# A change to a kernel

A Trainium2 kernel in Tile for eight cores. Each change is traced through the code before it is run; then its result is given, and at the end why.

## The inputs

From the reference program:

~~~python
kernel_name = 'mk_adj_resnorm_d4_adj_r2_918bee'
~~~

The reference program's inputs, by name, type and shape, before any split over the cores:

~~~text
x: bfloat16 [32, 256, 128]
adj: bfloat16 [32, 256, 256]
L0_gnn_W_t: bfloat16 [128, 128]
L0_gnn_b_t: bfloat16 [128]
L0_gnn_W_h: bfloat16 [128, 128]
L0_gnn_theta: bfloat16 [128, 128]
L1_gnn_eps: bfloat16 [1]
L1_gnn_W1: bfloat16 [128, 256]
L1_gnn_b1: bfloat16 [256]
L1_gnn_W2: bfloat16 [256, 128]
L1_gnn_b2: bfloat16 [128]
L2_gnn_w_se: bfloat16 [3, 128]
L2_gnn_b_se: bfloat16 [3]
L2_gnn_conv1_w: bfloat16 [128, 128, 1]
L2_gnn_bn1_g: bfloat16 [128]
L2_gnn_bn1_b: bfloat16 [128]
L2_gnn_bn1_m: bfloat16 [128]
L2_gnn_bn1_v: bfloat16 [128]
L2_gnn_conv2_w: bfloat16 [128, 128, 17]
L2_gnn_bn2_g: bfloat16 [128]
L2_gnn_bn2_b: bfloat16 [128]
L2_gnn_bn2_m: bfloat16 [128]
L2_gnn_bn2_v: bfloat16 [128]
L2_gnn_w_msg: bfloat16 [128, 128]
L2_gnn_b_msg: bfloat16 [128]
L2_gnn_w_ih: bfloat16 [384, 256]
L2_gnn_b_ih: bfloat16 [384]
L2_gnn_w_hh: bfloat16 [384, 128]
L2_gnn_b_hh: bfloat16 [384]
L3_gnn_W_q: bfloat16 [128, 128]
L3_gnn_W_k: bfloat16 [128, 128]
L3_gnn_W_v: bfloat16 [128, 128]
L3_gnn_W_e: bfloat16 [8, 1]
L3_gnn_W_o: bfloat16 [128, 128]
~~~

## The kernel

This version passes the check below.

~~~python
import ml_dtypes
import numpy as np
from concourse import bass, mybir
from concourse.libnrt import ArmIdentity
from concourse.replica_groups import get_dma_mask_from_physical
BF = mybir.dt.bfloat16
F32 = mybir.dt.float32
ACT = mybir.ActivationFunctionType
ALU = mybir.AluOpType
AX = mybir.AxisListType
NBAT = 4
NB = 1
NG = NBAT // NB
W = NB * 256
NBLK = NB * 2
NEG = -1.0e30
LIMIT = 1.0e24
BOUND = 86.0
BURST = 0
WARM = (18, 28, 256)
def input_shard_spec():
    c = ("core_a", "core_b", "hbm")
    spec = {"x": (c, None, None), "adj": (c, None, None)}
    for nme in ("L2_gnn_conv1_w", "L2_gnn_conv2_w"):
        spec[nme] = (c, None, None)
    for nme in ("L2_gnn_w_msg", "L2_gnn_w_ih", "L2_gnn_w_hh", "L3_gnn_W_q", "L3_gnn_W_k", "L3_gnn_W_v"):
        spec[nme] = (c, None)
    return spec
def _consts():
    bf = ml_dtypes.bfloat16
    eye = np.eye(128, dtype=np.float32)
    C = eye - 1.0 / 128
    J = np.full((128, 128), 1.0 / 128, np.float32)
    I3 = 3.0 * eye
    I2 = np.zeros((128, 2, 64), np.float32)
    for k in range(128):
        I2[k, :, k % 64] = 1.0
    pm = np.zeros((128, 2), np.float32)
    for k in range(128):
        pm[k, (k // 16) % 2] = 1.0
    blk = np.kron(np.eye(8, dtype=np.float32), np.ones((16, 16), np.float32))
    big = np.concatenate([eye, C, J, I3, I2.reshape(128, 128), pm, blk], axis=1)
    return big.astype(bf)
def kernel(tc, ins, outs):
    nc = tc.nc
    out = outs[0]
    from contextlib import ExitStack
    es = ExitStack()
    with es:
        const = es.enter_context(tc.tile_pool(name="const", bufs=1))
        wk = es.enter_context(tc.tile_pool(name="wk", bufs=4))
        wk2 = es.enter_context(tc.tile_pool(name="wk2", bufs=1))
        ps = es.enter_context(tc.tile_pool(name="ps", bufs=4, space=bass.MemoryType.PSUM))
        pS = es.enter_context(tc.tile_pool(name="pS", bufs=4, space=bass.MemoryType.PSUM))
        def ct(shape, dt, name):
            return const.tile(shape, dt, name=name, tag=name)
        turn = {"n": 0, "mix": True, "t": -1}
        def psum(name="p", dt=F32, big=None):
            n = 512 if dt == F32 else 1024
            if big is None:
                turn["n"] += 1
                big = turn["mix"] and turn["n"] % 8 < 4
            t = pS.tile([128, n], dt, name=name, tag="S") if big else ps.tile([128, n], dt, name=name, tag="p")
            if dt == F32 and WARM[0] <= turn["t"] < WARM[1]:
                filler(t, WARM[2])
            return t
        def filler(t, n):
            nc.tensor.matmul(t[:, 0:n], ones[:, 0:128], ones[:, 0:n], start=True, stop=True, skip_group_check=True)
        mm = nc.tensor.matmul
        keep = tc.keep_in_program_order
        cst = ct([128, 770], BF, "cst")
        cdram = nc.inline_tensor(_consts(), name="cst_table")
        x_sb = ct([128, NBAT, 2, 128], BF, "x_sb")
        adj_sb = ct([128, NBAT, 512], BF, "adj_sb")
        xr = ins["x"][:, :, :].rearrange("b (p q) d -> p b q d", q=2)
        ar = ins["adj"][:, :, :].rearrange("b (p q) m -> p b (q m)", q=2)
        w_h = ct([128, 128], BF, "w_h")
        w_t = ct([128, 128], BF, "w_t")
        theta = ct([128, 128], BF, "theta")
        btc = ct([128, 1], BF, "btc")
        ld = nc.sync.dma_start
        ldA = nc.scalar.dma_start
        ld(out=adj_sb[:, 0:1], in_=ar[:, 0:1])
        ldA(out=cst[:], in_=cdram[:])
        ldA(out=x_sb[:, 0:2], in_=xr[:, 0:2])
        ld(out=w_t[:], in_=ins["L0_gnn_W_t"][:, :])
        ld(out=theta[:], in_=ins["L0_gnn_theta"][:, :])
        ld(out=adj_sb[:, 1:2], in_=ar[:, 1:2])
        ld(out=w_h[:], in_=ins["L0_gnn_W_h"][:, :])
        ld(out=x_sb[:, 2:4], in_=xr[:, 2:4])
        ld(out=adj_sb[:, 2:4], in_=ar[:, 2:4])
        nc.gpsimd.dma_start(out=btc[:], in_=ins["L0_gnn_b_t"][:].rearrange("(d o) -> d o", o=1))
        every = [ct([128, 8, 256], BF, "every%d" % g) for g in range(NG)]
        chk = ct([128, NBAT], BF, "chk")
        chk1 = ct([1, NBAT], BF, "chk1")
        chk8 = ct([1, 8, NBAT], BF, "chk8")
        okt = ct([1, 1], mybir.dt.int32, "okt")
        ones = ct([128, 256], BF, "ones")
        nc.vector.memset(ones[:], 1.0)
        if BURST:
            wp = psum("warm")
            for _ in range(BURST):
                filler(wp, 256)
        mhalf = ct([128, NBAT * 2], F32, "mhalf")
        nc.vector.memset(mhalf[:], -0.5)
        warm = ct([128, 1], F32, "warm")
        nc.scalar.activation(out=warm[:], in_=mhalf[:, 0:1], func=ACT.Exp)
        VR = {}
        rows = ct([32, 128], BF, "rows")
        nc.vector.memset(rows[:], 0.0)
        order = [
            ("L1_gnn_b1", 2), ("L1_gnn_b2", 1),
            ("L2_gnn_bn1_g", 1), ("L2_gnn_bn2_g", 1), ("L2_gnn_bn1_b", 1), ("L2_gnn_bn2_b", 1),
            ("L2_gnn_bn1_m", 1), ("L2_gnn_bn2_m", 1), ("L2_gnn_bn1_v", 1), ("L2_gnn_bn2_v", 1),
            ("L2_gnn_b_ih", 3), ("L2_gnn_b_hh", 3),
        ]
        r = 0
        vec_dmas = []
        for nme, k in order:
            VR[nme] = r
            vec_dmas.append((rows[r:r + k, :], ins[nme][:].rearrange("(k d) -> k d", d=128)))
            r += k
        VR["w_se"] = r
        vec_dmas.append((rows[r:r + 3, :], ins["L2_gnn_w_se"][:, :]))
        w1 = ct([128, 256], BF, "w1")
        w2 = ct([128, 2, 128], BF, "w2")
        eps_b = ct([128, 1], BF, "eps_b")
        c2w = ct([16, 128, 17], BF, "c2w")
        wstk = ct([128, 128], BF, "wstk")
        wih = ct([48, 256], BF, "wih")
        wo = ct([128, 128], BF, "wo")
        we = ct([128, 8], BF, "we")
        bmsg = ct([128, 128], BF, "bmsg")
        nc.vector.memset(bmsg[:], 0.0)
        ld(out=c2w[:], in_=ins["L2_gnn_conv2_w"][:, :, :])
        for k, nme in enumerate(("L2_gnn_conv1_w", "L2_gnn_w_msg", "L3_gnn_W_q", "L3_gnn_W_k", "L3_gnn_W_v")):
            src = ins[nme][:, :, :].rearrange("o i k -> o (i k)") if k == 0 else ins[nme][:, :]
            ld(out=wstk[k * 16:(k + 1) * 16, :], in_=src)
        for o_, i_ in vec_dmas[:2]:
            ld(out=o_, in_=i_)
        ld(out=w2[:], in_=ins["L1_gnn_W2"][:, :].rearrange("(k p) d -> p k d", p=128))
        ld(out=w1[:], in_=ins["L1_gnn_W1"][:, :])
        ld(out=eps_b[:], in_=ins["L1_gnn_eps"][:].rearrange("(o k) -> o k", o=1).broadcast_to([128, 1]))
        for o_, i_ in vec_dmas[2:]:
            ld(out=o_, in_=i_)
        nc.gpsimd.dma_start(out=wstk[80:128, :], in_=ins["L2_gnn_w_hh"][:, :])
        nc.gpsimd.dma_start(out=wih[:], in_=ins["L2_gnn_w_ih"][:, :])
        ld(out=bmsg[0:1, :], in_=ins["L2_gnn_b_msg"][:].rearrange("(o d) -> o d", o=1))
        ld(out=wo[:], in_=ins["L3_gnn_W_o"][:, :])
        ld(out=we[:], in_=ins["L3_gnn_W_e"][:, :].rearrange("h o -> o h").broadcast_to([128, 8]))
        ident = cst[:, 0:128]
        Cc = cst[:, 128:256]
        Jm = cst[:, 256:384]
        I3 = cst[:, 384:512]
        I2 = cst[:, 512:640]
        pmb = cst[:, 640:642]
        blk = cst[:, 642:770]
        h1p = ct([128, NBAT, 272], BF, "h1p")
        nc.vector.memset(h1p[:, :, 0:8], 0.0)
        nc.vector.memset(h1p[:, :, 264:272], 0.0)
        BDv = ct([128, NBAT, 4, 4, 34], BF, "BDv")
        U = ct([128, NBAT * 2, 96], BF, "U")
        nc.vector.memset(U[:], 0.0)
        nc.vector.memset(U[:, :, 11:13], 1.0)
        nc.vector.memset(U[:, :, 41:43], 1.0)
        nc.vector.memset(BDv[:], 0.0)
        nc.vector.memset(BDv[0:64, :, :, :, 16:17], 1.0)
        nc.vector.memset(BDv[64:128, :, :, :, 33:34], 1.0)
        pm = ct([128, 2], F32, "pm")
        nc.vector.tensor_copy(out=pm[:], in_=pmb)
        adjT = ct([128, NBAT, 2, 256], BF, "adjT")
        mskT = ct([128, NBAT, 2, 256], BF, "mskT")
        AM = ct([128, NBAT, 2, 2, 256], BF, "AM")
        xT = ct([128, NBAT * 256], BF, "xT")
        def rsq(dst, src, eps, t=None):
            n = dst.shape[1]
            if t is None:
                t = wk.tile([128, n], F32, name="rq", tag="rq")[:]
            nc.vector.tensor_scalar(out=t, in0=src, scalar1=eps, scalar2=None, op0=ALU.add)
            nc.gpsimd.tensor_tensor(out=dst, in0=t, in1=mhalf[:, 0:n], op=ALU.pow)
        normb = ct([128, NBAT * 2], BF, "normb")
        degs = ct([128, NBAT * 2], F32, "degs")
        xs = ct([128, NBAT * 2, 128], BF, "xs")
        def prep(g):
            b0 = g * NB
            for b in range(b0, b0 + NB):
                tp = psum("adjt", BF)
                for qm in range(2):
                    for qn in range(2):
                        o = (qm * 2 + qn) * 128
                        nc.tensor.transpose(
                            tp[:, o:o + 128],
                            adj_sb[:, b, qn * 256:(qn + 1) * 256].rearrange("p (m q) -> p q m", q=2)[:, qm, :],
                            ident)
                (nc.vector.tensor_copy if b < 2 else nc.scalar.copy)(
                    out=adjT[:, b].rearrange("p q n -> p (q n)"), in_=tp[:, 0:512])
            tp = psum("xt", BF)
            for k in range(NBLK):
                nc.tensor.transpose(tp[:, k * 128:(k + 1) * 128], x_sb[:, b0 + k // 2, k % 2, :], ident)
            nc.scalar.copy(out=xT[:, b0 * 256:b0 * 256 + W], in_=tp[:, 0:W])
            yield
            dp = psum("deg")
            for k in range(NBLK):
                for q in range(2):
                    mm(dp[:, k:k + 1], adjT[:, b0 + k // 2, q, (k % 2) * 128:(k % 2 + 1) * 128], ones[:, 0:1],
                       start=q == 0, stop=q == 1)
            rsq(normb[:, b0 * 2:b0 * 2 + NBLK], dp[:, 0:NBLK], 1e-6, degs[:, b0 * 2:b0 * 2 + NBLK])
            yield
        def prep_mask():
            keep(nc.vector.tensor_scalar(
                out=mskT[:], in0=adjT[:], scalar1=0.0, scalar2=NEG, op0=ALU.is_equal, op1=ALU.mult))
            for h in range(2):
                nc.sync.dma_start(out=AM[0:64, :, :, h, :], in_=adjT[h * 64:(h + 1) * 64])
                nc.sync.dma_start(out=AM[64:128, :, :, h, :], in_=mskT[h * 64:(h + 1) * 64])
        cols = ct([128, 32], F32, "cols")
        hb = ct([128, 8], F32, "hb")
        w_hn = ct([128, 128], BF, "w_hn")
        w2c = ct([128, 2, 128], BF, "w2c")
        I1 = ct([128, 128], BF, "I1")
        b2c = ct([128, 1], F32, "b2c")
        def prep_w0():
            nc.vector.tensor_scalar(out=hb[:, 0:1], in0=btc[:], scalar1=0.5, scalar2=None, op0=ALU.mult)
            nc.vector.tensor_scalar(out=w_hn[:], in0=w_h[:], scalar1=-1.0, scalar2=None, op0=ALU.mult)
        def col(nme, k=0):
            c = VR[nme] + k
            return cols[:, c:c + 1]
        def prep_w1():
            tp = psum("vt", BF)
            nc.tensor.transpose(tp[:, 0:32], rows[:], ident[0:32, 0:32])
            nc.vector.tensor_copy(out=cols[:], in_=tp[:, 0:32])
            sm = wk.tile([128, 2], F32, name="sm", tag="sm")
            keep(nc.vector.tensor_reduce(out=sm[:], in_=w2[:], axis=AX.X, op=ALU.add))
            nc.vector.tensor_scalar(out=sm[:], in0=sm[:], scalar1=1.0 / 128, scalar2=None, op0=ALU.mult)
            for k in range(2):
                nc.vector.tensor_scalar(out=w2c[:, k, :], in0=w2[:, k, :], scalar1=sm[:, k:k + 1], scalar2=None, op0=ALU.subtract)
            e1 = wk.tile([128, 1], F32, name="e1", tag="e1")
            keep(nc.vector.tensor_scalar(out=e1[:], in0=eps_b[:], scalar1=1.0, scalar2=None, op0=ALU.add))
            nc.vector.tensor_scalar(out=I1[:], in0=ident, scalar1=e1[:], scalar2=None, op0=ALU.mult)
            b2b = wk.tile([128, 1], BF, name="b2b", tag="b2b")
            nc.vector.tensor_copy(out=b2b[:], in_=col("L1_gnn_b2"))
            p = psum("b2")
            mm(p[:, 0:1], Cc, b2b[:], start=True, stop=True)
            nc.vector.tensor_copy(out=b2c[:], in_=p[:, 0:1])
        bnv = ct([128, 4], F32, "bnv")
        loc = ct([128, 496], BF, "loc")
        rcv = ct([128, 8, 496], BF, "rcv")
        allA = ct([128, 22, 8, 16], BF, "allA")
        allB = ct([128, 3, 8, 48], BF, "allB")
        wA = [allA[:, k].rearrange("p r o -> p (r o)") for k in range(22)]
        wB = [allB[:, k].rearrange("p r o -> p (r o)") for k in range(3)]
        c2T, c1T, wmT, wkT, wvT = wA[0:17], wA[17], wA[18], wA[20], wA[21]
        wiT = [[wB[1 + c][:, g * 128:(g + 1) * 128] for g in range(3)] for c in range(2)]
        whT = [wB[0][:, g * 128:(g + 1) * 128] for g in range(2)]
        whn = ct([128, 128], BF, "whn")
        seT = ct([128, 3], BF, "seT")
        gb = ct([128, 4], F32, "gb")
        def prep_w2a():
            g_, b_, m_, v_ = (cols[:, VR["L2_gnn_bn1_" + z]:VR["L2_gnn_bn1_" + z] + 2] for z in "gbmv")
            rs = wk.tile([128, 2], F32, name="rs", tag="rs")
            rsq(rs[:], v_, 1e-5)
            nc.vector.tensor_tensor(out=bnv[:, 0:2], in0=rs[:], in1=g_, op=ALU.mult)
            t = wk.tile([128, 2], F32, name="rt", tag="rt")
            nc.vector.tensor_tensor(out=t[:], in0=m_, in1=bnv[:, 0:2], op=ALU.mult)
            nc.vector.tensor_tensor(out=bnv[:, 2:4], in0=b_, in1=t[:], op=ALU.subtract)
            nc.vector.tensor_copy(out=seT[:], in_=cols[:, VR["w_se"]:VR["w_se"] + 3])
            bi, bh = VR["L2_gnn_b_ih"], VR["L2_gnn_b_hh"]
            t = wk.tile([128, 2], F32, name="gt", tag="gt")
            nc.vector.tensor_tensor(out=t[:], in0=cols[:, bi:bi + 2], in1=cols[:, bh:bh + 2], op=ALU.add)
            nc.vector.tensor_scalar(out=gb[:, 0:2], in0=t[:], scalar1=0.5, scalar2=None, op0=ALU.mult)
            nc.vector.tensor_scalar(out=gb[:, 3:4], in0=cols[:, bh + 2:bh + 3], scalar1=0.5, scalar2=None, op0=ALU.mult)
            nc.vector.tensor_tensor(out=gb[:, 2:3], in0=cols[:, bi + 2:bi + 3], in1=gb[:, 3:4], op=ALU.add)
        def spread():
            cc = link["cc"]
            tp = psum("wt", BF)
            for t in range(17):
                nc.tensor.transpose(tp[:, t * 16:t * 16 + 16], c2w[:, :, t], ident[0:16, 0:16])
            nc.tensor.transpose(tp[:, 272:400], wstk[:], ident)
            for k in range(2):
                nc.tensor.transpose(tp[:, 400 + k * 48:448 + k * 48], wih[:, k * 128:(k + 1) * 128], ident[0:48, 0:48])
            nc.scalar.copy(out=loc[:], in_=tp[:, 0:496])
            inc = cc.remote_dma_broadcast_einops(rcv[:], loc[:], remote_sem=cc.sems[NG + 1],
                                                 repeat="R p f -> S p R f")
            cc.wait_inc(cc.sems[NG + 1], inc, acquire=[rcv[:]])
        def gather(lo, hi):
            keep(nc.vector.tensor_copy(
                out=allA[:, lo:hi], in_=rcv[:, :, lo * 16:hi * 16].rearrange("p r (u o) -> p u r o", o=16)))
        def prep_w2b():
            keep(nc.vector.tensor_copy(
                out=allB[:], in_=rcv[:, :, 352:496].rearrange("p r (u o) -> p u r o", o=48)))
            keep(nc.vector.tensor_scalar(out=whn[:], in0=wB[0][:, 256:384], scalar1=0.5, scalar2=None, op0=ALU.mult))
            keep(nc.vector.tensor_scalar(out=wqT0[:], in0=wA[19], scalar1=0.25, scalar2=None, op0=ALU.mult))
        wqT = ct([128, 128], BF, "wqT")
        woT = ct([128, 128], BF, "woT")
        WB = ct([128, 4, 128], BF, "WB")
        wqT0 = ct([128, 128], BF, "wqT0")
        pen = ct([128, 1], F32, "pen")
        eighth = ct([128, 1], F32, "eighth")
        nc.vector.memset(eighth[:], 0.125)
        def prep_w3():
            p = psum("wo")
            mm(p[:, 0:128], wo[:], Cc, start=True, stop=True)
            nc.vector.tensor_copy(out=woT[:], in_=p[:, 0:128])
            yield
            Gs = []
            for w_, nm in ((wqT0[:], "gq"), (wkT, "gk")):
                p = psum(nm)
                mm(p[:, 0:128], w_, w_, start=True, stop=True)
                G = wk2.tile([128, 128], BF, name=nm, tag=nm)
                nc.vector.tensor_tensor(out=G[:], in0=p[:, 0:128], in1=blk, op=ALU.mult)
                Gs.append(G)
            yield
            p = psum("gt")
            mm(p[:, 0:128], Gs[0][:], Gs[1][:], start=True, stop=True)
            mm(p[:, 128:256], Gs[1][:], Gs[0][:], start=True, stop=True)
            T = wk2.tile([128, 256], BF, name="gT", tag="gT")
            nc.scalar.copy(out=T[:], in_=p[:, 0:256])
            yield
            p = psum("gt2")
            mm(p[:, 0:128], T[:, 128:256], T[:, 0:128], start=True, stop=True)
            jT = wk2.tile([128, 128], BF, name="jk", tag="jk")
            ssT = wk2.tile([128, 1], BF, name="ssT", tag="ssT")
            with nc.allow_low_precision("a bound with margin"):
                nc.scalar.activation(out=jT[:], in_=p[:, 0:128], func=ACT.Square, accum_out=ssT[:])
            yield
            md = wk2.tile([128, 2], F32, name="md", tag="md")
            nc.vector.tensor_reduce(out=md[:, 0:1], in_=we[:], axis=AX.X, op=ALU.max, apply_absolute_value=True)
            nc.vector.tensor_reduce(out=md[:, 1:2], in_=degs[:], axis=AX.X, op=ALU.max)
            nc.vector.tensor_tensor(out=md[:, 0:1], in0=md[:, 0:1], in1=md[:, 1:2], op=ALU.mult)
            p = psum("gh")
            mm(p[:, 0:1], blk, ssT[:], start=True, stop=True)
            hs8 = wk2.tile([128, 1], F32, name="hs8", tag="hs8")
            nc.vector.tensor_copy(out=hs8[:], in_=p[:, 0:1])
            nc.gpsimd.tensor_tensor(out=hs8[:], in0=hs8[:], in1=eighth[:], op=ALU.pow)
            yield
            nc.vector.scalar_tensor_tensor(out=hs8[:], in0=hs8[:], scalar=128.0, in1=md[:, 0:1],
                                           op0=ALU.mult, op1=ALU.add)
            okp = wk2.tile([128, 1], BF, name="okp", tag="okp")
            nc.vector.tensor_scalar(out=okp[:], in0=hs8[:], scalar1=BOUND, scalar2=None, op0=ALU.is_le)
            yield
            p = psum("ga")
            mm(p[:, 0:1], ones[:, 0:128], okp[:], start=True, stop=True)
            fl = wk2.tile([128, 1], F32, name="fl", tag="fl")
            nc.vector.tensor_scalar(out=fl[:], in0=p[:, 0:1], scalar1=127.5, scalar2=None, op0=ALU.is_ge)
            nc.vector.tensor_scalar(out=pen[:], in0=fl[:], scalar1=-1.0e30, scalar2=1.0e30, op0=ALU.mult, op1=ALU.add)
            nc.vector.tensor_scalar(out=wqT[:], in0=wqT0[:], scalar1=fl[:], scalar2=None, op0=ALU.mult)
            wes = wk2.tile([128, 8], BF, name="wes", tag="wes")
            nc.vector.tensor_scalar(out=wes[:], in0=we[:], scalar1=fl[:], scalar2=None, op0=ALU.mult)
            yield
            nc.gpsimd.tensor_tensor(
                out=WB[0:64].rearrange("k g (a j) -> k g a j", a=2),
                in0=I2[0:64].rearrange("k (a j) -> k a j", a=2).unsqueeze(1).broadcast_to([64, 4, 2, 64]),
                in1=wes[0:64].rearrange("k (g a) -> k g a", a=2).unsqueeze(3).broadcast_to([64, 4, 2, 64]),
                op=ALU.mult)
            nc.gpsimd.tensor_copy(out=WB[64:128], in_=I2[64:128].unsqueeze(1).broadcast_to([64, 4, 128]))
        def bslice(g):
            return range(g * NB, (g + 1) * NB)
        def lnN(c_ps, dst, nm):
            ss = wt([128, NBLK], F32, "ss" + nm)
            junk = wt([128, 128], BF, "jk")
            for k in range(NBLK):
                nc.scalar.activation(out=junk[:], in_=c_ps[:, k * 128:(k + 1) * 128], func=ACT.Square,
                                     scale=float(128 ** -0.5), accum_out=ss[:, k:k + 1])
            yield
            rs = wt([128, NBLK], F32, "rsn")
            rsq(rs[:], ss[:], 1e-5)
            yield
            nc.vector.tensor_tensor(
                out=dst, in0=c_ps[:, 0:W].rearrange("p (k d) -> p k d", d=128),
                in1=rs[:].unsqueeze(2).broadcast_to([128, NBLK, 128]), op=ALU.mult)
        st = {}
        def wt(shape, dt, nm):
            return wk.tile(shape, dt, name=nm, tag=nm)
        def wt2(shape, dt, nm):
            return wk2.tile(shape, dt, name="slow_" + nm, tag="slow_" + nm)
        def rowscale(rs):
            rb = psum("rb")
            for k in range(NBLK):
                mm(rb[:, k * 128:(k + 1) * 128], rs[:, k:k + 1].broadcast_to([128, 128]), ident, start=True, stop=True)
            return rb
        def L0(g):
            b0 = g * NB
            gs = slice(b0 * 256, b0 * 256 + W)
            nc.vector.tensor_tensor(
                out=xs[:, b0 * 2:b0 * 2 + NBLK, :], in0=x_sb[:, b0:b0 + NB].rearrange("p b q d -> p (b q) d"),
                in1=normb[:, b0 * 2:b0 * 2 + NBLK].unsqueeze(2).broadcast_to([128, NBLK, 128]), op=ALU.mult)
            nrm = wt([128, W], F32, "nrm")
            yield
            nbp = rowscale(normb[:, b0 * 2:b0 * 2 + NBLK])
            nc.scalar.copy(out=nrm[:], in_=nbp[:, 0:W])
            ap_ = psum("agg")
            for i, b in enumerate(bslice(g)):
                for q in range(2):
                    mm(ap_[:, i * 256:(i + 1) * 256], xs[:, b * 2 + q, :], adjT[:, b, q, :], start=q == 0, stop=q == 1)
            yield
            hs = wt([128, W], BF, "hs")
            nc.vector.tensor_tensor(out=hs[:], in0=ap_[:, 0:W], in1=nrm[:], op=ALU.mult)
            yield
            lg = psum("lg")
            mm(lg[:, 0:W], w_t[:], xT[:, gs], start=True, stop=True)
            t = wt([128, W], BF, "t0")
            nc.scalar.activation(out=t[:], in_=lg[:, 0:W], func=ACT.Tanh, scale=0.5, bias=hb[:, 0:1])
            yield
            gt = wt([128, W], BF, "g0")
            nc.vector.tensor_scalar(out=gt[:], in0=t[:], scalar1=0.5, scalar2=0.5, op0=ALU.mult, op1=ALU.add)
            yield
            het = psum("het")
            mm(het[:, 0:W], w_h[:], xT[:, gs], start=True, stop=True)
            Q = psum("Q")
            mm(Q[:, 0:W], w_hn[:], xT[:, gs], start=True, stop=False)
            mm(Q[:, 0:W], theta[:], hs[:], start=False, stop=True)
            yield
            u = wt([128, W], BF, "u0")
            nc.vector.tensor_tensor(out=u[:], in0=Q[:, 0:W], in1=gt[:], op=ALU.mult)
            yield
            o = wt([128, W], BF, "o0")
            nc.vector.tensor_tensor(out=o[:], in0=het[:, 0:W], in1=u[:], op=ALU.add)
            yield
            rl = wt([128, W], BF, "rl")
            nc.scalar.activation(out=rl[:], in_=o[:], func=ACT.Relu, scale=-1.0)
            ex = wt([128, W], BF, "ex")
            nc.scalar.activation(out=ex[:], in_=rl[:], func=ACT.Exp, scale=-1.0)
            c = psum("c0")
            for k in range(NBLK):
                s = slice(k * 128, (k + 1) * 128)
                mm(c[:, s], xT[:, b0 * 256 + k * 128:b0 * 256 + (k + 1) * 128], Cc, start=k == 0, stop=False,
                   skip_group_check=True)
            for j, tt in enumerate((o, rl, ex)):
                for k in range(NBLK):
                    s = slice(k * 128, (k + 1) * 128)
                    mm(c[:, s], tt[:, s], Cc, start=False, stop=j == 2, skip_group_check=True)
            yield
            x1 = wt([128, NBLK, 128], BF, "x1")
            yield
            yield from lnN(c, x1[:], "0")
            st["x1", g] = x1
            yield
        def lnT(c, x_out, bias, eps, nm):
            sq = wt([128, W], BF, "sq")
            nc.scalar.activation(out=sq[:], in_=c[:, 0:W], func=ACT.Square, bias=bias if bias is not None else 0.0)
            csb = wt([128, W], BF, "csb")
            if bias is None:
                nc.scalar.copy(out=csb[:], in_=c[:, 0:W])
            else:
                nc.scalar.activation(out=csb[:], in_=c[:, 0:W], func=ACT.Identity, bias=bias)
            yield
            vp = psum("var")
            for k in range(NBLK):
                mm(vp[:, k:k + 1], sq[:, k * 128:(k + 1) * 128], Jm[:, 0:1], start=True, stop=True)
            rs = wt([128, NBLK], BF, "rsT")
            yield
            rsq(rs[:], vp[:, 0:NBLK], eps)
            yield
            rb = rowscale(rs)
            yield
            nc.vector.tensor_tensor(out=x_out, in0=rb[:, 0:W], in1=csb[:], op=ALU.mult)
        def L1(g):
            x1 = st["x1", g]
            hp = psum("h1")
            first = True
            for i, b in enumerate(bslice(g)):
                cs = slice(i * 256, (i + 1) * 256)
                mm(hp[:, cs], x1[:, i * 2, :], adjT[:, b, 0, :], start=first, stop=False, skip_group_check=True)
                first = False
                mm(hp[:, cs], x1[:, i * 2 + 1, :], adjT[:, b, 1, :], start=False, stop=False, skip_group_check=True)
                for q in range(2):
                    k = i * 2 + q
                    mm(hp[:, k * 128:(k + 1) * 128], x1[:, k, :], I1[:], start=False, stop=True, skip_group_check=True)
            yield
            hT = wt([128, W], BF, "hT")
            nc.scalar.copy(out=hT[:], in_=hp[:, 0:W])
            yield
            uT = wt([128, 2, W], BF, "uT")
            for k in range(2):
                up = psum("u1")
                mm(up[:, 0:W], w1[:, k * 128:(k + 1) * 128], hT[:], start=True, stop=True)
                if k == 0:
                    nc.scalar.activation(out=uT[:, k, :], in_=up[:, 0:W], func=ACT.Relu, bias=col("L1_gnn_b1", k))
                else:
                    nc.vector.tensor_scalar(out=uT[:, k, :], in0=up[:, 0:W], scalar1=col("L1_gnn_b1", k), scalar2=0.0,
                                            op0=ALU.add, op1=ALU.max)
            yield
            c = psum("c1")
            mm(c[:, 0:W], w2c[:, 0, :], uT[:, 0, :], start=True, stop=False, skip_group_check=True)
            mm(c[:, 0:W], w2c[:, 1, :], uT[:, 1, :], start=False, stop=False, skip_group_check=True)
            for k in range(NBLK):
                mm(c[:, k * 128:(k + 1) * 128], x1[:, k, :], ident, start=False, stop=True, skip_group_check=True)
            x2 = wt([128, W], BF, "x2T")
            yield from lnT(c, x2[:], b2c[:], 1e-5, "1")
            st["x2", g] = x2
            yield
        def L2(g):
            b0 = g * NB
            x2 = st["x2", g]
            p = psum("cv1")
            mm(p[:, 0:W], c1T, x2[:], start=True, stop=True)
            nc.scalar.activation(
                out=h1p[:, b0:b0 + NB, 8:264].rearrange("c b (p q) -> c b q p", q=2),
                in_=p[:, 0:W].rearrange("c (b q p) -> c b q p", b=NB, q=2),
                func=ACT.Relu, bias=bnv[:, 2:3], scale=bnv[:, 0:1])
            k0 = b0 * 2
            sp = psum("s")
            for k in range(NBLK):
                mm(sp[:, k * 3:k * 3 + 3], x2[:, k * 128:(k + 1) * 128], seT[:], start=True, stop=True)
            yield
            spv = sp[:, 0:NBLK * 3].rearrange("p (k c) -> p k c", c=3)
            Ug = U[:, k0:k0 + NBLK, :]
            def two(c0, step, w):
                return Ug[:, :, c0:c0 + 2 * step].rearrange("p k (r c) -> p k r c", r=2)[:, :, :, 0:w]
            qh = wt([128, NBLK], F32, "qh")
            nc.scalar.copy(out=two(32, 6, 3), in_=spv.unsqueeze(2).broadcast_to([128, NBLK, 2, 3]))
            jq = wt([128, 3], F32, "jq")
            for k in range(NBLK):
                nc.scalar.activation(out=jq[:], in_=spv[:, k, :], func=ACT.Square, scale=float(0.5 ** 0.5),
                                     accum_out=qh[:, k:k + 1])
            yield
            nc.vector.tensor_tensor(out=Ug[:, :, 35:38], in0=spv, in1=Ug[:, :, 32:35], op=ALU.subtract)
            nc.vector.tensor_scalar(out=two(0, 3, 3), in0=Ug[:, :, 32:35].unsqueeze(2).broadcast_to([128, NBLK, 2, 3]),
                                    scalar1=-1.0, scalar2=None, op0=ALU.mult)
            nc.vector.tensor_copy(out=two(9, 34, 1), in_=qh[:].unsqueeze(2).unsqueeze(3).broadcast_to([128, NBLK, 2, 1]))
            nc.vector.tensor_scalar(out=Ug[:, :, 6:9], in0=Ug[:, :, 35:38], scalar1=-1.0, scalar2=None, op0=ALU.mult)
            nc.vector.tensor_tensor(out=two(10, 34, 1), in0=qh[:].unsqueeze(2).unsqueeze(3).broadcast_to([128, NBLK, 2, 1]),
                                    in1=two(9, 34, 1), op=ALU.subtract)
            yield
            cvp = psum("cv2")
            for t in range(17):
                mm(cvp[:, 0:W], c2T[t], h1p[:, b0:b0 + NB, t:t + 256], start=t == 0, stop=t == 16)
            yield
            tp = psum("ut", BF)
            for k in range(NBLK):
                nc.tensor.transpose(tp[0:64, k * 128:(k + 1) * 128], Ug[:, k, 0:64], ident)
            yield
            LT = wt([16, W], BF, "LT")
            RT = wt([16, W], BF, "RT")
            nc.vector.tensor_copy(out=LT[:], in_=tp[0:16, 0:W])
            nc.scalar.copy(out=RT[:], in_=tp[32:48, 0:W])
            yield
            A = wt([128, NB, 2, 256], BF, "A")
            for i in range(NB):
                dp = psum("dist")
                for q in range(2):
                    k = i * 2 + q
                    mm(dp[:, q * 256:(q + 1) * 256], LT[:, k * 128:(k + 1) * 128], RT[:, i * 256:(i + 1) * 256],
                       start=True, stop=True)
                nc.scalar.activation(out=A[:, i].rearrange("p q n -> p (q n)"), in_=dp[:, 0:512], func=ACT.Exp, scale=-2.0)
                nc.vector.tensor_tensor(out=A[:, i], in0=A[:, i], in1=adjT[:, b0 + i], op=ALU.mult)
            yield
            mp = psum("msg")
            for k in range(NBLK):
                s = slice(k * 128, (k + 1) * 128)
                mm(mp[:, s], x2[:, s], wmT, start=True, stop=False)
                mm(mp[:, s], ones[:, 0:128], bmsg[:], start=False, stop=True)
            yield
            msg = wt([128, NBLK, 128], BF, "msg")
            nc.vector.tensor_scalar(out=msg[:].rearrange("p k d -> p (k d)"), in0=mp[:, 0:W], scalar1=0.0, scalar2=None, op0=ALU.max)
            yield
            yield
            xc0 = wt([128, W], BF, "xc0")
            if True:
                for i in range(NB):
                    cs = slice(i * 256, (i + 1) * 256)
                    nc.vector.scalar_tensor_tensor(
                        out=xc0[:, cs].rearrange("c (q p) -> c q p", q=2),
                        in0=cvp[:, cs].rearrange("c (p q) -> c q p", q=2),
                        scalar=bnv[:, 1:2], in1=x2[:, cs].rearrange("c (q p) -> c q p", q=2),
                        op0=ALU.mult, op1=ALU.add)
            xc = wt([128, W], BF, "xc")
            nc.vector.tensor_scalar(out=xc[:], in0=xc0[:], scalar1=bnv[:, 3:4], scalar2=0.0, op0=ALU.add, op1=ALU.max)
            yield
            np_ = psum("nmp")
            for i in range(NB):
                for q in range(2):
                    mm(np_[:, i * 256:(i + 1) * 256], msg[:, i * 2 + q, :], A[:, i, q, :], start=q == 0, stop=q == 1)
            yield
            xn = wt([128, W], BF, "xn")
            nc.vector.tensor_copy(out=xn[:], in_=np_[:, 0:W])
            def gate(gi, with_h, with_i):
                p = psum("g%d" % gi)
                terms = []
                if with_h:
                    terms.append((whn[:] if gi == 2 else whT[gi], x2))
                if with_i:
                    terms += [(wiT[0][gi], xc), (wiT[1][gi], xn)]
                for j, (w_, x_) in enumerate(terms):
                    mm(p[:, 0:W], w_, x_[:], start=j == 0, stop=j == len(terms) - 1)
                return p
            yield
            pr = gate(0, True, True)
            yield
            tr = wt([128, W], BF, "tr")
            nc.scalar.activation(out=tr[:], in_=pr[:, 0:W], func=ACT.Tanh, scale=0.5, bias=gb[:, 0:1])
            yield
            ph = gate(2, True, False)
            yield
            v = wt([128, W], F32, "vv")
            nc.vector.scalar_tensor_tensor(out=v[:], in0=ph[:, 0:W], scalar=gb[:, 3:4], in1=tr[:], op0=ALU.add, op1=ALU.mult)
            yield
            pn = gate(2, True, True)
            yield
            w_ = wt([128, W], F32, "ww")
            nc.vector.tensor_tensor(out=w_[:], in0=pn[:, 0:W], in1=v[:], op=ALU.add)
            yield
            nn = wt([128, W], BF, "nn")
            nc.scalar.activation(out=nn[:], in_=w_[:], func=ACT.Tanh, bias=gb[:, 2:3])
            yield
            df = wt([128, W], BF, "df")
            nc.vector.tensor_tensor(out=df[:], in0=x2[:], in1=nn[:], op=ALU.subtract)
            pz = gate(1, True, True)
            tz = wt([128, W], BF, "tz")
            nc.scalar.activation(out=tz[:], in_=pz[:, 0:W], func=ACT.Tanh, scale=0.5, bias=gb[:, 1:2])
            yield
            f2 = wt([128, W], BF, "f2")
            nc.vector.tensor_tensor(out=f2[:], in0=tz[:], in1=df[:], op=ALU.mult)
            yield
            c = psum("c2")
            mm(c[:, 0:W], I3, x2[:], start=True, stop=False)
            mm(c[:, 0:W], Cc, nn[:], start=False, stop=False)
            mm(c[:, 0:W], Cc, f2[:], start=False, stop=True)
            x3 = wt([128, W], BF, "x3T")
            yield from lnT(c, x3[:], None, 4e-5, "2")
            st["x3", g] = x3
            yield
        def project(g, x3, Ob):
            tp = psum("ot", BF)
            for k in range(NBLK):
                nc.tensor.transpose(tp[:, k * 128:(k + 1) * 128], Ob[:, k, :], ident)
            yield
            OT = wt([128, W], BF, "OT")
            nc.vector.tensor_copy(out=OT[:], in_=tp[:, 0:W])
            yield
            c = psum("c3")
            for k in range(NBLK):
                s = slice(k * 128, (k + 1) * 128)
                mm(c[:, s], OT[:, s], woT[:], start=True, stop=False)
                mm(c[:, s], x3[:, s], ident, start=False, stop=True)
            yield
            yield from lnN(c, y_of(g), "3")
        def L3(g):
            b0 = g * NB
            x3 = st["x3", g]
            qp = psum("q")
            mm(qp[:, 0:W], wqT[:], x3[:], start=True, stop=True)
            yield
            qT = wt([128, W], BF, "qT")
            nc.vector.tensor_copy(out=qT[:], in_=qp[:, 0:W])
            yield
            kp = psum("k")
            mm(kp[:, 0:W], wkT, x3[:], start=True, stop=True)
            BDk = wt([128, NB * 4, 2, 64], BF, "BDk")
            yield
            for a in range(2):
                nc.vector.tensor_scalar(
                    out=BDk[:, :, a, :], in0=kp[:, 0:W].rearrange("p (k j) -> p k j", j=64),
                    scalar1=pm[:, a:a + 1], scalar2=None, op0=ALU.mult)
            yield
            vp = psum("v")
            for k in range(NBLK):
                s = slice(k * 128, (k + 1) * 128)
                mm(vp[:, s], x3[:, s], wvT, start=True, stop=True)
            for h in range(2):
                for a in range(2):
                    nc.vector.tensor_copy(
                        out=BDv[a * 64:(a + 1) * 64, b0:b0 + NB, :, :, a * 17:a * 17 + 16]
                        .rearrange("p b (q h) g d -> p h (b q) g d", h=2)[:, h],
                        in_=vp[h * 64:(h + 1) * 64, 0:W].rearrange("p (k g a d) -> p a k g d", a=2, g=4, d=16)[:, a])
            yield
            Ob = wt([128, NBLK, 128], BF, "Ob")
            for i, b in enumerate(bslice(g)):
                op_ = psum("o")
                first = True
                pend = None
                def pv(u):
                    nonlocal first
                    PT, qj = u
                    for gx in range(4):
                        for qi in range(2):
                            for h in range(2):
                                mm(op_[:, (qi * 4 + gx) * 34:(qi * 4 + gx) * 34 + 34],
                                   PT[:, gx, h, qi * 128:(qi + 1) * 128],
                                   BDv[:, b, qj * 2 + h, gx, :],
                                   start=first, stop=(qj == 1 and h == 1), skip_group_check=True)
                                first = False
                for qj in range(2):
                    PT = wt([128, 4, 2, 256], BF, "PT")
                    for gp in range(2):
                        S = [psum("S%d" % gg, big=True) for gg in range(2)]
                        for gg in range(2):
                            mm(S[gg][:], WB[:, gp * 2 + gg, :], AM[:, b, qj].rearrange("p h n -> p (h n)"),
                               start=True, stop=False, skip_group_check=True)
                        for h in range(2):
                            for gg in range(2):
                                gx = gp * 2 + gg
                                ks = slice(gx * 32, gx * 32 + 32)
                                mm(S[gg][:, h * 256:(h + 1) * 256],
                                   BDk[ks, i * 4 + qj * 2 + h].rearrange("p a j -> p (a j)"),
                                   qT[ks, i * 256:(i + 1) * 256],
                                   start=False, stop=True, skip_group_check=True, tile_position=(gx * 32, 0))
                        for gg in range(2):
                            nc.scalar.activation(out=PT[:, gp * 2 + gg].rearrange("p h n -> p (h n)"), in_=S[gg][:],
                                                 func=ACT.Exp)
                        if gp == 0:
                            yield
                    yield
                    if pend is not None:
                        pv(pend)
                        yield
                    pend = (PT, qj)
                yield
                pv(pend)
                yield
                ov = op_[:, 0:272].rearrange("p (a d) -> p a d", d=17)
                rc = wt([128, 16, 1], F32, "rc")
                nc.vector.reciprocal(out=rc[:], in_=ov[:, :, 16:17])
                lr = wt([128, 16, 1], F32, "lr")
                nc.vector.scalar_tensor_tensor(
                    out=lr[:], in0=rc[:], scalar=1.0, in1=ov[:, :, 16:17], op0=ALU.mult, op1=ALU.add,
                    accum_out=chk[:, b:b + 1])
                if b == NBAT - 1:
                    agree()
                nc.vector.tensor_tensor(
                    out=Ob[:, i * 2:(i + 1) * 2, :].rearrange("p q (h d) -> p (q h) d", d=16),
                    in0=ov[:, :, 0:16], in1=rc[:].broadcast_to([128, 16, 16]), op=ALU.mult)
            yield
            yield from project(g, x3, Ob)
            yield
        def slow_L3():
            hm = wt2([128, 8], F32, "hm")
            nc.vector.tensor_reduce(out=hm[:], in_=ident.rearrange("p (h d) -> p h d", d=16), axis=AX.X, op=ALU.add)
            wef = wt2([128, 8], F32, "wef")
            nc.vector.tensor_copy(out=wef[:], in_=we[:])
            for b in range(NBAT):
                x3 = st["x3", b]
                qT = wt2([128, 256], BF, "qT")
                kT = wt2([128, 256], BF, "kT")
                for w_, d_ in ((wqT0[:], qT), (wkT, kT)):
                    p = psum("qk")
                    mm(p[:, 0:256], w_, x3[:], start=True, stop=True)
                    nc.vector.tensor_copy(out=d_[:], in_=p[:, 0:256])
                vN = wt2([128, 2, 128], BF, "vN")
                p = psum("v")
                for k in range(2):
                    mm(p[:, k * 128:(k + 1) * 128], x3[:, k * 128:(k + 1) * 128], wvT, start=True, stop=True)
                nc.vector.tensor_copy(out=vN[:].rearrange("p k d -> p (k d)"), in_=p[:, 0:256])
                Ob = wt2([128, 2, 128], BF, "Ob")
                adjN = [adj_sb[:, b, qi * 256:(qi + 1) * 256].rearrange("p (m q) -> p q m", q=2) for qi in range(2)]
                neg = wt2([128, 2, 2, 128], F32, "neg")
                for qi in range(2):
                    nc.vector.tensor_scalar(out=neg[:, qi], in0=adjN[qi], scalar1=0.0, scalar2=NEG,
                                            op0=ALU.is_equal, op1=ALU.mult)
                for h in range(8):
                    kh = wt2([128, 256], BF, "kh")
                    nc.vector.tensor_scalar(out=kh[:], in0=kT[:], scalar1=hm[:, h:h + 1], scalar2=None, op0=ALU.mult)
                    for qi in range(2):
                        p = psum("S")
                        mm(p[:, 0:256], qT[:, qi * 128:(qi + 1) * 128], kh[:], start=True, stop=True)
                        sc = wt2([128, 2, 128], F32, "sc")
                        nc.vector.scalar_tensor_tensor(
                            out=sc[:], in0=adjN[qi], scalar=wef[:, h:h + 1],
                            in1=p[:, 0:256].rearrange("p (q m) -> p q m", q=2), op0=ALU.mult, op1=ALU.add)
                        nc.vector.tensor_tensor(out=sc[:], in0=sc[:], in1=neg[:, qi], op=ALU.add)
                        mx = wt2([128, 1], F32, "mx")
                        nc.vector.tensor_reduce(out=mx[:], in_=sc[:], axis=AX.XY, op=ALU.max)
                        nc.vector.tensor_scalar(out=mx[:], in0=mx[:], scalar1=-1.0, scalar2=None, op0=ALU.mult)
                        P = wt2([128, 256], BF, "P")
                        l = wt2([128, 1], F32, "l")
                        nc.scalar.activation(out=P[:], in_=sc[:].rearrange("p q m -> p (q m)"), func=ACT.Exp,
                                             bias=mx[:], accum_out=l[:])
                        nc.vector.reciprocal(out=l[:], in_=l[:])
                        tp = psum("PT", BF)
                        for k in range(2):
                            nc.tensor.transpose(tp[:, k * 128:(k + 1) * 128], P[:, k * 128:(k + 1) * 128], ident)
                        PTs = wt2([128, 2, 128], BF, "PTs")
                        nc.vector.tensor_copy(out=PTs[:].rearrange("p k m -> p (k m)"), in_=tp[:, 0:256])
                        o = psum("o")
                        for k in range(2):
                            mm(o[:, 0:16], PTs[:, k, :], vN[:, k, h * 16:(h + 1) * 16], start=k == 0, stop=k == 1)
                        nc.vector.tensor_scalar(out=Ob[:, qi, h * 16:(h + 1) * 16], in0=o[:, 0:16], scalar1=l[:],
                                                scalar2=None, op0=ALU.mult)
                for _ in project(b, x3, Ob):
                    pass
        y_sb = ct([128, NBAT * 256], BF, "y_sb")
        def y_of(b):
            return y_sb[:, b * 256:(b + 1) * 256].rearrange("p (k d) -> p k d", d=128)
        orr = out[:, :, :].rearrange("(r b) (p q) d -> p r b (q d)", b=NBAT, q=2)
        link = {}
        place = {a.logical: a.pa for a in (ArmIdentity(k, n=128) for k in range(128))}
        def send(g):
            cc = link["cc"]
            nc.sync.dma_start(out=orr[:, 0:1, g, :], in_=y_sb[:, g * 256:(g + 1) * 256].unsqueeze(1))
            for arm in tc.SwitchCoreId([mybir.EngineType.Pool, mybir.EngineType.SP], n=128):
                rank = arm.logical % 8
                if rank == 0:
                    cc.wait_entry_barrier(synchronizes=[every[g][:]])
                    total = sum(mask(arm.logical + r).bit_count() for r in range(1, 8))
                    cc.wait_inc(cc.sems[g], total, acquire=[every[g][:]])
                    nc.sync.dma_start(out=orr[:, 1:8, g, :], in_=every[g][:, 1:8, :])
                else:
                    to = place[arm.logical - rank]
                    cc.remote_dma(every[g][:, rank, :], y_sb[:, g * 256:(g + 1) * 256], remote_sem=cc.sems[g],
                                  pid=to.pnc, routing_id=to.rid, dma_engine_mask=mask(arm.logical))
        def mask(logical):
            return get_dma_mask_from_physical(place[logical].phys, place[logical - logical % 8].phys)
        def resend(g):
            cc = link["cc"]
            inc = cc.remote_dma_broadcast_einops(every[g][:], y_sb[:, g * 256:(g + 1) * 256],
                                                 remote_sem=cc.sems[g], repeat="R p f -> S p R f")
            cc.wait_inc(cc.sems[g], inc, acquire=[every[g][:]])
            nc.sync.dma_start(out=orr[:, :, g, :], in_=every[g][:])
        def agree():
            cc = link["cc"]
            fp = psum("fp")
            mm(fp[0:1, 0:NBAT], ones[:, 0:1], chk[:], start=True, stop=True)
            nc.vector.tensor_scalar(out=chk1[:], in0=fp[0:1, 0:NBAT], scalar1=pen[0:1, :], scalar2=None, op0=ALU.add)
            inc = cc.remote_dma_broadcast_einops(chk8[:], chk1[:], remote_sem=cc.sems[NG], repeat="R p f -> S p R f")
            cc.wait_inc(cc.sems[NG], inc, acquire=[chk8[:]])
            tot = wt([1, 1], F32, "tot")
            nc.vector.tensor_reduce(out=tot[:], in_=chk8[:], axis=AX.XY, op=ALU.add)
            nc.vector.tensor_scalar(out=okt[:], in0=tot[:], scalar1=LIMIT, scalar2=None, op0=ALU.is_le)
        def thread(g):
            yield from prep(g)
            if g == 0:
                prep_w0()
            yield from L0(g)
            yield from L1(g)
            yield from L2(g)
            yield from L3(g)
            send(g)
        def weights():
            spread()
            yield
            yield
            prep_w1()
            yield
            prep_w2a()
            yield
            for _ in range(4):
                yield
            gather(17, 22)
            yield
            gather(0, 9)
            yield
            gather(9, 17)
            for _ in range(7):
                yield
            prep_w2b()
            yield
            yield from prep_w3()
            yield
            prep_mask()
        ths = [thread(g) for g in range(NG)]
        wth = weights()
        E = mybir.EngineType
        START = (0, 1, 2, 3)
        JOINT = 26
        LAG = (0, 3, 6, 9)
        WSTART = 8
        ev = []
        for g in range(NG):
            for k in range(120):
                ev.append((k + START[g] + (0 if k < JOINT else LAG[g]), g))
        for k in range(60):
            ev.append((WSTART + k, 9))
        ev.sort()
        def run(lo, hi):
            for t, g in ev:
                if lo <= t < hi:
                    turn["mix"], turn["t"] = t < MIX, t
                    next(wth if g == 9 else ths[g], None)
        REGION = 0
        MIX = 44
        with tc.collective(replica_groups=[list(range(8))], shared_outs=[e[:] for e in every] + [chk8[:], rcv[:]],
                           sems=NG + 2) as cc:
            link["cc"] = cc
            with tc.manual_schedule(engines={E.PE, E.DVE, E.Activation, E.Pool}):
                run(0, REGION)
            run(REGION, 1000)
        turn["mix"] = False
        ok = nc.values_load(okt[0:1, 0:1], min_val=0, max_val=1)
        with tc.If(ok == 0):
            slow_L3()
            with tc.collective(replica_groups=[list(range(8))], shared_outs=[e[:] for e in every], sems=NG) as cc:
                link["cc"] = cc
                for g in range(NG):
                    resend(g)
~~~

## The check

Each version is built for the chip and then run in the instruction-level simulator with its race detector on. The run must end, and the outputs must be finite and agree with the reference within bounds. A version can fail by a data race, a semaphore race, a deadlock, NaN or inf, wrong values, a read of memory that it has not written, or a refusal by the build. The simulator fills memory that was never written with NaN and refuses most reads of bytes that still belong to an earlier tile. Tile gives a tile its slot at its first write; tiles of one tag take their slots in the order in which the code first writes them, while other ready work may be reordered; a deadlock over slots is found when the kernel is built.

## Change 1, to the kernel above

~~~diff
--- before.py
+++ after.py
@@ -681,23 +681,21 @@
                                 first = False
                 for qj in range(2):
                     PT = wt([128, 4, 2, 256], BF, "PT")
-                    for gp in range(2):
-                        S = [psum("S%d" % gg, big=True) for gg in range(2)]
-                        for gg in range(2):
-                            mm(S[gg][:], WB[:, gp * 2 + gg, :], AM[:, b, qj].rearrange("p h n -> p (h n)"),
-                               start=True, stop=False, skip_group_check=True)
-                        for h in range(2):
-                            for gg in range(2):
-                                gx = gp * 2 + gg
-                                ks = slice(gx * 32, gx * 32 + 32)
-                                mm(S[gg][:, h * 256:(h + 1) * 256],
-                                   BDk[ks, i * 4 + qj * 2 + h].rearrange("p a j -> p (a j)"),
-                                   qT[ks, i * 256:(i + 1) * 256],
-                                   start=False, stop=True, skip_group_check=True, tile_position=(gx * 32, 0))
-                        for gg in range(2):
-                            nc.scalar.activation(out=PT[:, gp * 2 + gg].rearrange("p h n -> p (h n)"), in_=S[gg][:],
-                                                 func=ACT.Exp)
-                        if gp == 0:
+                    for h in range(2):
+                        S = [psum("S%d" % gp, big=True) for gp in range(2)]
+                        for gx in range(4):
+                            mm(S[gx // 2][:, gx % 2 * 256:gx % 2 * 256 + 256], WB[:, gx, :], AM[:, b, qj, h, :],
+                               start=gx % 2 == 0, stop=False, skip_group_check=True)
+                        for gx in (0, 2, 1, 3):
+                            ks = slice(gx * 32, gx * 32 + 32)
+                            mm(S[gx // 2][:, gx % 2 * 256:gx % 2 * 256 + 256],
+                               BDk[ks, i * 4 + qj * 2 + h].rearrange("p a j -> p (a j)"),
+                               qT[ks, i * 256:(i + 1) * 256],
+                               start=False, stop=True, skip_group_check=True, tile_position=(gx * 32, 0))
+                        for gp in range(2):
+                            nc.scalar.activation(out=PT[:, gp * 2:gp * 2 + 2, h, :],
+                                                 in_=S[gp][:].rearrange("p (g n) -> p g n", g=2), func=ACT.Exp)
+                        if h == 0:
                             yield
                     yield
                     if pend is not None:
~~~

### Trace

1. The diff is one hunk in `L3`, inside `for qj in range(2)`.
   - Loop: the `gp` loop becomes an `h` loop. `S = [psum("S%d" % gp, big=True) ...]` still takes two tiles of tag "S" per trip, from `pS` with 4 buffers.
   - Mask product: four 256-column matmuls into `S[gx // 2][:, gx % 2 * 256:...]`, reading `AM[:, b, qj, h, :]`, with `start=gx % 2 == 0`.
   - Score product: order `(0, 2, 1, 3)`, the same destinations, `tile_position=(gx * 32, 0)`.
   - Exp: one ScalarE instruction per bank, writing `PT[:, gp * 2:gp * 2 + 2, h, :]`.
   - Yield: `if gp == 0` becomes `if h == 0`.

2. Shapes and indices. `AM` is `[128, NBAT, 2, 2, 256]`, so `AM[:, b, qj, h, :]` is `[128, 256]`, the h-th half of the block that the old code streamed in 512 columns. `WB[:, gx, :]` is `[128, 128]`. The destination is columns 0:256 for gx 0 and 2, and 256:512 for gx 1 and 3. An F32 tile from `psum` has 512 columns, 2 KiB, so each S is exactly one bank and gx = 3 ends at column 512. The index part closes.

3. Exp and `PT`. The input `S[gp][:].rearrange("p (g n) -> p g n", g=2)` is `[128, 2, 256]`, matching the output slice of `PT`, which is `[128, 4, 2, 256]`. With h = 0, gp = 0 it writes `PT[:, 0:2, 0, :]`; with h = 1, gp = 1 it writes `PT[:, 2:4, 1, :]`. The four writes cover all 8 (gx, h) blocks. `pv` reads `PT[:, gx, h, qi * 128:(qi + 1) * 128]`, all of them written before its call. ScalarE may read PSUM and write SBUF, so the operands are legal.

4. Does the single `start` per bank destroy anything? For `S[0]`, gx = 0 has `start=True`: bits of the bank are cleared and columns 0:256 overwritten. Then gx = 1 has `start=False` on 256:512, where the bits are clear, so it overwrites and sets them. The Trainium skill's PSUM page gives exactly this idiom: `first_mm` only on the first matmul in the bank, later groups on disjoint columns. `S[1]` behaves alike with gx = 2 and 3. Every score product then accumulates on set bits. Arithmetic closes, taken one matmul after another.

5. Slots and yields. Old: two trips of two tiles per qj; new: the same. First writes come in order S0 (gx = 0), then S1 (gx = 2). Each tile's Exp follows within the same trip, so at most two are held before release by this block. `big=True` bypasses `turn["n"]`, so the alternation of other tiles is unmoved. One yield per qj remains in the loop, so the step counts are unchanged. No new deadlock over tag "S" follows.

6. Now the row tiles. The score product takes `ks = slice(gx * 32, gx * 32 + 32)`, a contraction of 32 rows, with `tile_position=(gx * 32, 0)`. Row tiles are 0, 32, 64 and 96; the column tile is 0 with 128 output columns, hence all four quadrants of the bank.
   Old trip, gp = 0: order (h0, gx 0), (h0, gx 1), (h1, gx 0), (h1, gx 1). gx 0 writes `S[0]` only and gx 1 writes `S[1]` only. Each bank receives partial-height writes from a single row tile; two neighbours of different row tiles lie in different banks.
   New trip, h = 0: gx 0 (row tile 0) to `S[0]`, gx 2 (row tile 64) to `S[1]`, gx 1 (row tile 32) to `S[0]`, gx 3 (row tile 96) to `S[1]`. Each bank now receives two different row tiles.

7. Is the write of gx 1 kept from overlapping that of gx 0 in bank `S[0]`? The columns are disjoint, 0:256 against 256:512. The Trainium skill's PSUM page says that two TensorE writes from different row tiles into one bank × quadrant raise the collision and that software must synchronise them; it keys the hazard on bank and quadrant, not on address. Disjoint columns do not close it.

8. Does the interleaving with gx 2 close it? Between gx 0 and gx 1 stands one matmul on row tile 64. It uses neither row group 0 nor row group 32, so it does not hold the array against either. The Trainium skill's TensorE page gives matmuls on distinct row groups a start spacing of about 4 ns, running concurrently. gx 1 therefore starts some 8 ns after gx 0, while 256 columns take about 107 ns warm at 2.4 GHz. The two write `S[0]` together for most of that span. The same holds for gx 2 and gx 3 in `S[1]`. The order `(0, 2, 1, 3)` only avoids adjacency in the queue.

9. Does Tile add a wait? Both matmuls are TensorE instructions on one tile. Tile gives two TensorE instructions queue order only, and that is stated to be enough except across row tiles. Nothing in the hunk adds a wait, and no other engine touches the bank between the two. Program-order completion does not prevent simultaneous writes, since the streams overlap before either completes.

10. Do the neighbours close or widen it? The mask matmuls use all 128 rows, so they share row groups with each score product and are ordered with it. The Exp on ScalarE reads after both products by Tile's dependency. The unordered pairs are thus exactly (gx 0, gx 1) and (gx 2, gx 3). They recur for each h, qj and batch: 2 × 2 × 2 × 4 = 32 pairs, the first in the first trip of thread 0.

11. Weighing. Shapes, bits, slots, `PT` coverage and yields close. The remaining fault is two row tiles writing one bank and the same quadrants with nothing ordering them; it arises in every score trip, whatever the schedule of other threads. Forecast: the race detector should report a PSUM bank conflict in the score matmuls, ahead of any comparison of values. The residual doubt is whether the detector treats queue order on TensorE as sufficient there.

Verdict before the run: it fails with a data race (chance of passing: 10 in 100).

### Result

The version failed with a data race.

~~~text
concourse.bass_interp.WorkerRaceCondition: Worker process crashed during simulation: 1 (exit code 1), 2 (exit code 1), 3 (exit code 1), 4 (exit code 1), 5 (exit code 1), 6 (exit code 1), 7 (exit code 1), 8 (exit code 1)
Worker 1 raised bass_rust.PsumBankConflict: PSUM bank conflict (core 0): PE WRITE(S0_1200) and the earlier PE WRITE(S0_1200) both use PSUM bank 7, partitions 0-31, and nothing orders them: the earlier instruction is PE instruction #816 and engine PE is only synchronized with PE instructions through #794. PSUM collision: two Tensor Engine matmuls from different row tiles (stationary operands at SBUF partitions 0 and 32, tiling mode 32x128) write the same PSUM bank quadrant (partitions 0-127 and 0-127) without ordering. The PE array runs different row tiles of one tiling mode concurrently; on tr [cut]
Prior Instruction I-1206 :  PE Matmult out=[dt.float32@S0_1200_set:[[512, 128], [1, 256]]] in=[dt.bfloat16@qT_1141_set:[[256, 32], [1, 256]], dt.bfloat16@BDk_1158_set:[[512, 32], [1, 128]]] start_tensor_calc=False stop_tensor_calc=True tile_size=(32, 128) tile_position=(0, 0) ldweights=False  layer=timed_kernel
Current Instruction I-1208 :  PE Matmult out=[dt.float32@S0_1200_set+256:[[512, 128], [1, 256]]] in=[dt.bfloat16@qT_1141_set+8192:[[256, 32], [1, 256]], dt.bfloat16@BDk_1158_set+16384:[[512, 32], [1, 128]]] start_tensor_calc=False stop_tensor_calc=True tile_size=(32, 128) tile_position=(32, 0) ldweights=False  update:S[PE_88]+=3 layer=timed_kernel
Prior Instruction Traceback:
File "kernel.py", line 873, in kernel
run(REGION, 1000)
File "kernel.py", line 865, in run
next(wth if g == 9 else ths[g], None)
File "kernel.py", line 823, in thread
yield from L3(g)
File "kernel.py", line 691, in L3
~~~

## Trying a fix

Steps 6 to 10 found this fault. I-1206 is the score product of gx 0, row tile 0, and I-1208 that of gx 1, row tile 32, both into `S0_1200`, bank 7. A repair can order the second row tile behind the first in each bank; a VectorE read between them does.

~~~diff
--- before.py
+++ after.py
@@ -687,4 +687,5 @@
                             mm(S[gx // 2][:, gx % 2 * 256:gx % 2 * 256 + 256], WB[:, gx, :], AM[:, b, qj, h, :],
                                start=gx % 2 == 0, stop=False, skip_group_check=True)
+                        hold = wt([128, 3], F32, "jq")
                         for gx in (0, 2, 1, 3):
                             ks = slice(gx * 32, gx * 32 + 32)
@@ -693,4 +694,6 @@
                                qT[ks, i * 256:(i + 1) * 256],
                                start=False, stop=True, skip_group_check=True, tile_position=(gx * 32, 0))
+                            if gx % 2 == 0:
+                                nc.vector.tensor_copy(out=hold[:, gx // 2:gx // 2 + 1], in_=S[gx // 2][:, 0:1])
                         for gp in range(2):
                             nc.scalar.activation(out=PT[:, gp * 2:gp * 2 + 2, h, :],
~~~

The VectorE copy reads what gx 0 or 2 wrote, so it waits for that product. Tile serialises two engines on one bank, so gx 1 or 3 waits for the copy: a semaphore chain between the row tiles. Tag "jq" keeps its size, so no space is added. Risks are a bank tracker that lets disjoint columns pass, and the extra VectorE work in the slot order. Both look small, and the values do not change. Chance of passing: 80 in 100.

The patched version passed the check.

The pass bears out the chain PE, VectorE, PE: the detector accepts it between both row-tile pairs, and the values stay within bounds. The patched version was not run on a chip. The patch cures the fault and keeps one Exp per bank. It gives up the overlap of the two row tiles within each bank, and makes TensorE wait on 32 small copies per core into `hold` that nothing reads. Filling each bank from one gx would need no such copy.

## Why change 1 failed

The rule that decides the case is in the message and on the Trainium skill's PSUM page: different row tiles of one tiling mode may not write one bank and quadrant unordered, whatever the columns.

Before the change, each `S[gg]` took the two halves h of a single gx. Its score writes came from one row tile, and the concurrent neighbour went to the other bank.

A chip would show the fault too: the PSUM page reports error 1004 for such writes at four or more fp32 columns per matmul; these write 256.

The trace in hindsight. Steps 6 to 9 decided it.

Step 6 is false in "partial-height" (its "from a single row tile" is right): the output is `[512, 128]`, all 128 partitions; only the contraction is 32 rows. The step's own "all four quadrants" is right.

Step 10's count is right: over h, qj and batch, 2 × 2 × 4 = 16 trips with two pairs each give 32 pairs per core.

The result settles step 11's doubt whether the detector accepts queue order: it does not. The patched version shows that it accepts a wait through VectorE. No run measured the overlap times of step 8.

To carry over. When score or other small-contraction matmuls with different `tile_position` rows are regrouped into PSUM tiles, check that no bank and quadrant receives two different row tiles of one tiling mode with nothing ordering them; disjoint columns and an interleaved matmul on a third row tile do not order them.
